# A change to a kernel

A Trainium2 kernel in Tile for eight cores. Each change is traced through the code before it is run; then its result is given, and at the end why.

## The inputs

From the reference program:

~~~python
kernel_name = 'mk_seq_postln_d1_jaxref_r4_ab91af'
_drawn_inputs = setup_float32
def setup_float32(seed: int=0):
    np.random.seed(seed)
    _w = jnp.asarray
    def _L0_attn_setup():
        import jax, jax.numpy as jnp
        import numpy as np
        H, HKV, HD = (16, 4, 128)
        def _rope(x, cos, sin):
            xr = x.reshape(*x.shape[:-1], HD // 2, 2)
            a, b = (xr[..., 0], xr[..., 1])
            c = cos[None, :, None, :]
            s = sin[None, :, None, :]
            return jnp.stack([a * c - b * s, a * s + b * c], axis=-1).reshape(x.shape)
        key = jax.random.key(0)
        ks = jax.random.split(key, 5)
        B, T, C = (2, 512, 512)
        std = 0.02
        return {'x': jax.random.normal(ks[0], (B, T, C), jnp.float32), 'Wq': jax.random.normal(ks[1], (C, H * HD), jnp.float32) * std, 'bq': jnp.zeros((H * HD,), jnp.float32), 'Wk': jax.random.normal(ks[2], (C, HKV * HD), jnp.float32) * std, 'bk': jnp.zeros((HKV * HD,), jnp.float32), 'Wv': jax.random.normal(ks[3], (C, HKV * HD), jnp.float32) * std, 'bv': jnp.zeros((HKV * HD,), jnp.float32), 'Wo': jax.random.normal(ks[4], (H * HD, C), jnp.float32) * std, 'bo': jnp.zeros((C,), jnp.float32)}
    _L0_attn_in = _L0_attn_setup()
    def _L0_ffn_setup():
        import jax, jax.numpy as jnp
        import numpy as np
        TOP_K = 8
        CAPACITY = 256
        key = jax.random.key(0)
        k1, k2, k3, k4 = jax.random.split(key, 4)
        B, S, H, E, I = (2, 256, 512, 64, 192)
        hidden_states = jax.random.normal(k1, (B, S, H), dtype=jnp.float32)
        router_weight = jax.random.normal(k2, (E, H), dtype=jnp.float32) * 0.02
        gate_up_proj = jax.random.normal(k3, (E, H, 2 * I), dtype=jnp.float32) * 0.02
        down_proj = jax.random.normal(k4, (E, I, H), dtype=jnp.float32) * 0.02
        return {'hidden_states': hidden_states, 'router_weight': router_weight, 'gate_up_proj': gate_up_proj, 'down_proj': down_proj}
    _L0_ffn_in = _L0_ffn_setup()
    _d = {'L0_attn_x': _L0_attn_in['x'], 'L0_attn_Wq': _L0_attn_in['Wq'], 'L0_attn_bq': _L0_attn_in['bq'], 'L0_attn_Wk': _L0_attn_in['Wk'], 'L0_attn_bk': _L0_attn_in['bk'], 'L0_attn_Wv': _L0_attn_in['Wv'], 'L0_attn_bv': _L0_attn_in['bv'], 'L0_attn_Wo': _L0_attn_in['Wo'], 'L0_attn_bo': _L0_attn_in['bo'], 'L0_ffn_router_weight': _L0_ffn_in['router_weight'], 'L0_ffn_gate_up_proj': _L0_ffn_in['gate_up_proj'], 'L0_ffn_down_proj': _L0_ffn_in['down_proj']}
    _x0 = _d['L0_attn_x']
    _d['L0_attn_x'] = jax.random.normal(jax.random.fold_in(jax.random.key(0), 1), (1, 2048, 512), dtype=_x0.dtype)
    del _x0
    return _d
def setup_float32(seed=0):
    import zlib
    import numpy as np
    out = dict(_drawn_inputs(seed))
    spreads = {'L0_attn_bq': (0.0, 0.8),
     'L0_attn_bk': (0.0, 0.8),
     'L0_attn_bv': (0.0, 0.1),
     'L0_attn_bo': (0.0, 0.1)}
    factors = {'L0_attn_Wq': 3.572,
     'L0_attn_Wk': 3.514,
     'L0_ffn_router_weight': 5.471,
     'L0_ffn_gate_up_proj': 4.936,
     'L0_ffn_down_proj': 4.934}
    for name, (base, spread) in spreads.items():
        noise = np.random.default_rng([zlib.crc32(name.encode()), seed]).standard_normal(out[name].shape)
        drawn = base * np.exp(spread * noise) if base else spread * noise
        out[name] = jnp.asarray(drawn.astype(out[name].dtype))
    for name, factor in factors.items():
        out[name] = (out[name] * factor).astype(out[name].dtype)
    return out
def setup_inputs():
    return {k: jnp.asarray(v).astype(jnp.bfloat16) for k, v in setup_float32(0).items()}
~~~

## The kernel

This version passes the check below.

~~~python
import contextlib
import ml_dtypes
import numpy as np
import concourse.bass as bass
from concourse import mybir
BF = mybir.dt.bfloat16
F32 = mybir.dt.float32
I32 = mybir.dt.int32
U32 = mybir.dt.uint32
FR = mybir.dt.float32r
KM = 64.0
A = mybir.ActivationFunctionType
O = mybir.AluOpType
X = mybir.AxisListType.X
G8 = [list(range(8))]
T, C, NB = 2048, 512, 16
def input_shard_spec():
    return {
        "L0_attn_Wk": (None, ("core_a", "core_b")),
        "L0_attn_bk": (("core_a", "core_b"),),
        "L0_attn_Wv": (None, ("core_a", "core_b")),
        "L0_attn_bv": (("core_a", "core_b"),),
        "L0_attn_Wq": (None, "hbm"),
        "L0_attn_bq": ("hbm",),
        "L0_ffn_gate_up_proj": (("core_a", "core_b", "hbm"), None, None),
        "L0_ffn_down_proj": (("core_a", "core_b", "hbm"), None, None),
    }
CONST = {}
def _consts():
    bf = ml_dtypes.bfloat16
    p = np.arange(128)
    cols = {}
    cols["ident"] = np.eye(128)
    cols["ustrict"] = (p[:, None] < p[None, :]).astype(float)
    cols["ones"] = np.ones((128, 128))
    cols["iota1"] = np.tile(np.arange(16.0)[None], (128, 1))
    cols["iota2"] = np.tile(np.arange(16.0)[None] + 1, (128, 1))
    cols["diag"] = (p[:, None] // 16 == np.arange(8)[None]).astype(float)
    cols["delta"] = (p[:, None] % 16 == np.arange(16)[None]).astype(float)
    b = np.arange(16)
    cols["bidx"] = np.tile(1.0 + b[None].astype(float), (128, 1))
    cols["diagx"] = np.tile(np.repeat(cols["diag"], 16, 1), (1, 3))
    cols["neg"] = np.where(p[:, None] > p[None, :], -1e30, 0.0)
    off, out = {}, []
    pos = 0
    for k, v in cols.items():
        off[k] = (pos, v.shape[1])
        out.append(v)
        pos += v.shape[1]
    packed = np.concatenate(out, 1).astype(bf)
    pf = np.zeros((128, 2), np.float32)
    pf[:, 0] = p
    pf[:, 1] = 2048 + p
    d = np.arange(128)
    theta = (1.0 / 10000.0 ** (np.arange(0, 128, 2, dtype=np.float32) / np.float32(128))).astype(np.float32)
    fr = (np.arange(T, dtype=np.float32)[:, None] * theta[None, :]).astype(np.float32)
    cos = np.cos(fr.astype(np.float64)).T[d // 2]
    sin = np.sin(fr.astype(np.float64)).T[d // 2] * np.where(d % 2 == 0, -1.0, 1.0)[:, None]
    tab = np.stack([cos, sin], 1).astype(np.float32)
    tab = tab.reshape(128, 2, 4, 512).transpose(2, 0, 1, 3)
    return off, packed, pf, tab
def kernel(tc, ins, outs):
    nc = tc.nc
    off, packed, pf, tab = _consts()
    c_packed = nc.inline_tensor(packed, name="c_packed")
    c_pf = nc.inline_tensor(pf, name="c_pf")
    c_tab = nc.inline_tensor(np.ascontiguousarray(tab.reshape(4 * 128, 1024)), name="c_tab")
    c_idf = nc.inline_tensor(np.eye(128, dtype=np.float32), name="c_idf")
    x_d = ins["L0_attn_x"][0]
    out_d = outs[0][0]
    pid = nc.partition_id()
    x1_d = nc.dram_tensor("x1_d", [T, C], BF)
    y_d = nc.dram_tensor("y_d", [T + 128, C], BF)
    with tc.sbuf_pool(name="cst", bufs=1) as cst, tc.sbuf_pool(name="wk", bufs=2) as wk:
        def T1(shape, dt, name, tag=None):
            return cst.tile(shape, dt, name=name, tag=tag or name)
        cp = T1([128, packed.shape[1]], BF, "cp")
        nc.scalar.dma_start(out=cp[:], in_=c_packed[:, :])
        x_sb = T1([128, NB, C], BF, "x_sb", tag="big0")
        xv = x_d.rearrange("(b p) c -> p b c", p=128)
        tab_sb = T1([128, 4, 2, 512], F32, "tab_sb", tag="big1")
        def cc(k):
            return cp[:, off[k][0]:off[k][0] + off[k][1]]
        ident = cc("ident")
        j = pid // 2
        wq = T1([128, 4, 2, 128], BF, "wq")
        wqv = ins["L0_attn_Wq"].rearrange("(a p) n -> p a n", p=128)
        wk_sb = T1([128, 4, 128], BF, "wk_sb")
        wv_sb = T1([128, 4, 128], BF, "wv_sb")
        bqk = T1([128, 3], BF, "bqk")
        bv = T1([128, 128], BF, "bv")
        idf = T1([128, 128], F32, "idf")
        bo = T1([128, C], BF, "bo")
        pfs = T1([128, 2], F32, "pfs")
        rw = T1([64, C], BF, "rw")
        xo = T1([128, 2, C], BF, "xo")
        zt = T1([128, C], BF, "zt")
        def load_x(i):
            nc.sync.dma_start(out=x_sb[:, 4 * i:4 * i + 4, :], in_=xv[:, 4 * i:4 * i + 4, :])
        def load_tab(i):
            nc.sync.dma_start(out=tab_sb[:, i], in_=c_tab[128 * i:128 * i + 128, :].rearrange("p (s t) -> p s t", s=2))
        load_x(0)
        nc.scalar.dma_start(out=wk_sb[:], in_=ins["L0_attn_Wk"].rearrange("(a p) n -> p a n", p=128))
        with nc.allow_non_contiguous_dma(reason="bias columns"):
            nc.scalar.dma_start(out=bqk[:, 2:3], in_=ins["L0_attn_bk"][:].rearrange("(p o) -> p o", o=1))
            for i in range(2):
                nc.scalar.dma_start(out=bqk[:, i:i + 1], in_=ins["L0_attn_bq"][bass.ds(j * 128 + 512 * i, 128)].rearrange("(p o) -> p o", o=1))
        load_tab(0)
        for i in range(2):
            nc.scalar.dma_start(out=wq[:, :, i, :], in_=wqv[:, :, bass.ds(j * 128 + 512 * i, 128)])
        nc.scalar.dma_start(out=wv_sb[:], in_=ins["L0_attn_Wv"].rearrange("(a p) n -> p a n", p=128))
        bqkf = T1([128, 3], F32, "bqkf")
        nc.vector.tensor_copy(bqkf[:, 0:2], bqk[:, 0:2])
        nc.vector.tensor_scalar(bqkf[:, 2:3], bqk[:, 2:3], KM, None, op0=O.mult)
        nc.scalar.dma_start(out=bv[:], in_=ins["L0_attn_bv"][:].rearrange("(o n) -> o n", o=1).to_broadcast([128, 128]))
        nc.scalar.dma_start(out=idf[:], in_=c_idf[:, :])
        nc.gpsimd.memset(zt[:], 0.0)
        zd = y_d[:, :].rearrange("(a p) c -> p a c", p=128)
        for i in range(1, 4):
            load_x(i)
            load_tab(i)
        wo = T1([128, 16, C], FR, "wo")
        wov = ins["L0_attn_Wo"].rearrange("(h p) n -> p h n", p=128)
        for h in range(0, 16, 4):
            nc.gpsimd.dma_start(out=wo[:, h:h + 4, :], in_=wov[:, h:h + 4, :])
        nc.sync.dma_start(out=bo[:], in_=ins["L0_attn_bo"][:].rearrange("(o n) -> o n", o=1).to_broadcast([128, C]))
        nc.sync.dma_start(out=pfs[:], in_=c_pf[:, :])
        nc.sync.dma_start(out=rw[:], in_=ins["L0_ffn_router_weight"][:, :])
        for c in range(2):
            nc.sync.dma_start(out=xo[:, c, :], in_=x_d[bass.ds(pid * 128 + 1024 * c, 128), :])
        nc.sync.dma_start(out=zd, in_=zt[:].unsqueeze(1).to_broadcast([128, 17, C]))
        es = contextlib.ExitStack()
        at = es.enter_context(tc.sbuf_pool(name="at", bufs=2))
        xT = T1([128, 4, T], BF, "xT", tag="big2")
        kk = T1([128, 2, T], FR, "kk")
        vr = T1([128, NB, 128], FR, "vr")
        ones32 = T1([128, 128], F32, "ones32")
        nc.vector.memset(ones32[:], 1.0)
        onesr = T1([128, 128], FR, "onesr")
        nc.vector.tensor_copy(onesr[:], ones32[:])
        mone = T1([128, 1], F32, "mone")
        nc.gpsimd.memset(mone[:], -1.0)
        osend = {}
        D = T1([128, 2, 3, 16], F32, "D")
        wrT = T1([128, 4, 64], FR, "wrT")
        xb = T1([128, 2, C], F32, "xb")
        x1 = T1([128, 2, C], F32, "x1")
        x1b = T1([128, 2, C], BF, "x1b")
        msend = T1([128, 2, 8, 2, 8], BF, "msend")
        mrecv = T1([128, 2, 8, 16], BF, "mrecv")
        mhalf = T1([128, 1], F32, "mhalf")
        nc.vector.memset(mhalf[:], -0.5)
        SWAP = [i ^ 1 for i in range(32)]
        with tc.psum_pool(name="psS", bufs=2) as psS, tc.psum_pool(name="psV", bufs=2) as psV, tc.psum_pool(name="psM", bufs=2) as psM:
            def transpose_x(g):
                ps = psM.tile([128, 4, 256], BF, name="mi")
                for bb in range(2):
                    for a in range(4):
                        nc.tensor.transpose(ps[:, a, bb * 128:bb * 128 + 128], x_sb[:, 2 * g + bb, a * 128:a * 128 + 128], ident)
                if g % 2 == 0:
                    nc.vector.tensor_copy(xT[:, :, g * 256:g * 256 + 256], ps[:])
                else:
                    nc.scalar.copy(xT[:, :, g * 256:g * 256 + 256], ps[:])
            def proj(n, s):
                ps = psM.tile([128, 512], F32, name="mi")
                for a in range(4):
                    w = wq[:, a, s, :] if s < 2 else wk_sb[:, a, :]
                    nc.tensor.matmul(ps[:], lhsT=w, rhs=xT[:, a, n * 512:n * 512 + 512], start=(a == 0), stop=(a == 3))
                raw = at.tile([128, 512], F32, name="raw")
                nc.scalar.activation(raw[:], ps[:], A.Identity, bias=bqkf[:, s:s + 1], scale=1.0 if s < 2 else KM)
                sw = at.tile([128, 512], F32, name="sw")
                nc.vector.stream_shuffle(sw[:].bitcast(U32), raw[:].bitcast(U32), SWAP)
                nc.gpsimd.tensor_tensor(out=raw[:], in0=raw[:], in1=tab_sb[:, n, 0], op=O.mult)
                nc.vector.tensor_tensor(out=sw[:], in0=sw[:], in1=tab_sb[:, n, 1], op=O.mult)
                nc.vector.tensor_tensor(out=raw[:], in0=raw[:], in1=sw[:], op=O.add)
                if s < 2:
                    aa = at.tile([128, 2, 512], FR, name="aa", bufs=3)
                    nc.scalar.activation(aa[:, 0], raw[:], A.Copy, scale=1.0 - 1.0 / KM)
                    nc.vector.tensor_tensor(out=aa[:, 1], in0=raw[:], in1=aa[:, 0], op=O.subtract)
                    return aa
                b1 = kk[:, 0, n * 512:n * 512 + 512]
                nc.scalar.activation(b1, raw[:], A.Copy, scale=1.0 / KM)
                nc.vector.scalar_tensor_tensor(kk[:, 1, n * 512:n * 512 + 512], b1, -(KM - 1.0), raw[:], op0=O.mult, op1=O.add)
            def projv(n):
                ps = psM.tile([128, 4, 128], F32, name="mi")
                for t in range(4):
                    for a in range(4):
                        nc.tensor.matmul(ps[:, t, :], lhsT=xT[:, a, n * 512 + t * 128:n * 512 + t * 128 + 128], rhs=wv_sb[:, a, :], start=(a == 0), stop=(a == 3))
                nc.vector.tensor_tensor(out=vr[:, 4 * n:4 * n + 4, :], in0=ps[:], in1=bv[:].unsqueeze(1).to_broadcast([128, 4, 128]), op=O.add)
            def attn(n, i, aa, fillers):
                if (n // 2, i) not in osend:
                    osend[n // 2, i] = T1([128, 8, 128], FR, f"osend{n // 2}{i}", tag=f"osend{i}")
                os = osend[n // 2, i]
                pv = psV.tile([128, 512], F32, name="pv")
                acc = at.tile([128, 2, 512], F32, name="acc", tag="acc", bufs=2)
                accr = at.tile([128, 2, 512], FR, name="accr", bufs=1)
                nc.gpsimd.memset(acc[:, 1, 0:128], 0.0)
                ng = 2 * n + 2
                groups = [(4 * n, 4 * n + 1), (4 * n + 2, 4 * n + 3)] + [(2 * g, 2 * g + 1) for g in range(2 * n)]
                def scores(g):
                    s = psS.tile([128, 2, 512], F32, name="s")
                    p = at.tile([128, 2, 512], FR, name="p", bufs=3)
                    for jj, kc in enumerate(groups[g]):
                        lo = max(0, kc - 4 * n) * 128
                        for u in range(2):
                            nc.tensor.matmul(s[:, jj, lo:512], lhsT=kk[:, u, kc * 128:kc * 128 + 128], rhs=aa[:, u, lo:512], start=(u == 0), stop=(u == 1 and kc < 4 * n), skip_group_check=True)
                        if kc >= 4 * n:
                            nc.tensor.matmul(s[:, jj, lo:lo + 128], lhsT=ident, rhs=cc("neg"), start=False, stop=True, skip_group_check=True)
                    if g >= 2:
                        nc.scalar.activation(p[:], s[:], A.Exp, scale=0.25)
                    else:
                        for jj, kc in enumerate(groups[g]):
                            lo = (kc - 4 * n) * 128
                            nc.scalar.activation(p[:, jj, lo:512], s[:, jj, lo:512], A.Exp, scale=0.25)
                    return p
                def pvmm(g, p):
                    for jj, kc in enumerate(groups[g]):
                        lo = max(0, kc - 4 * n) * 128
                        nc.tensor.matmul(pv[:, lo:512], lhsT=vr[:, kc, :], rhs=p[:, jj, lo:512], start=(g == 0 and jj == 0), stop=(g == ng - 1 and jj == 1), skip_group_check=True)
                    last = accr if g == ng - 1 else acc
                    if g == 0:
                        nc.vector.tensor_copy(acc[:, 0, :], p[:, 0, :])
                        nc.vector.tensor_copy(acc[:, 1, 128:512], p[:, 1, 128:512])
                    elif g == 1:
                        nc.vector.tensor_tensor(out=acc[:, 0, 256:512], in0=acc[:, 0, 256:512], in1=p[:, 0, 256:512], op=O.add)
                        nc.vector.tensor_tensor(out=acc[:, 1, 384:512], in0=acc[:, 1, 384:512], in1=p[:, 1, 384:512], op=O.add)
                        if last is accr:
                            nc.vector.tensor_copy(accr[:], acc[:])
                    else:
                        nc.vector.tensor_tensor(out=last[:], in0=acc[:], in1=p[:], op=O.add)
                ps_ = [scores(0), scores(1)]
                for g in range(2, ng):
                    ps_.append(scores(g))
                    pvmm(g - 2, ps_[g - 2])
                    if fillers:
                        fillers.pop(0)()
                for g in range(ng - 2, ng):
                    pvmm(g, ps_[g])
                    if fillers and n == 0:
                        fillers.pop(0)()
                while fillers:
                    fillers.pop(0)()
                def fin1():
                    lp = psM.tile([128, 4, 2], F32, name="mi")
                    for t in range(4):
                        for jj in range(2):
                            nc.tensor.matmul(lp[:, t, :], lhsT=accr[:, jj, t * 128:t * 128 + 128], rhs=onesr[:, 0:2], start=(jj == 0), stop=(jj == 1))
                    rl = at.tile([128, 4], F32, name="rl")
                    nc.vector.reciprocal(rl[:].unsqueeze(2), lp[:, :, 0:1])
                    rr = at.tile([128, 4], FR, name="rr")
                    nc.vector.tensor_copy(rr[:], rl[:])
                    nc.vector.tensor_tensor(out=rl[:], in0=rl[:], in1=rr[:], op=O.subtract)
                    rd = at.tile([128, 2, 4, 128], FR, name="rd", tag="acc", bufs=2)
                    idb = idf[:].unsqueeze(1).to_broadcast([128, 4, 128])
                    nc.gpsimd.tensor_tensor(out=rd[:, 1], in0=idb, in1=rl[:].unsqueeze(2).to_broadcast([128, 4, 128]), op=O.mult)
                    nc.vector.tensor_tensor(out=rd[:, 0], in0=idb, in1=rr[:].unsqueeze(2).to_broadcast([128, 4, 128]), op=O.mult)
                    st["rd"] = rd
                def fin2():
                    rd = st.pop("rd")
                    lb = psM.tile([128, 512], F32, name="mi")
                    for u in range(2):
                        nc.tensor.matmul(lb[:], lhsT=onesr[:], rhs=rd[:, u].rearrange("p t q -> p (t q)"), start=(u == 0), stop=(u == 1))
                    ls = at.tile([128, 512], F32, name="ls", tag="raw")
                    nc.scalar.copy(ls[:], lb[:])
                    nc.vector.tensor_tensor(out=os[:, (4 * n) % 8:(4 * n) % 8 + 4, :], in0=pv[:].rearrange("p (t q) -> p t q", t=4), in1=ls[:].rearrange("p (t q) -> p t q", t=4), op=O.mult)
                return [fin1, fin2]
            def setup_misc():
                ps = psM.tile([128, 4, 64], BF, name="mi")
                for a in range(4):
                    nc.tensor.transpose(ps[:, a, :], rw[:, a * 128:a * 128 + 128], ident[0:64, 0:64])
                nc.vector.tensor_copy(wrT[:], ps[:])
                nc.gpsimd.tensor_tensor(out=xb[:], in0=xo[:], in1=bo[:].unsqueeze(1).to_broadcast([128, 2, C]), op=O.add)
            def layernorm(dst, src):
                st = wk.tile([128, 6], F32, name="bst")
                nc.vector.bn_stats(st[:], src)
                mv = wk.tile([128, 2], F32, name="bmv")
                nc.vector.bn_aggr(mv[:], st[:])
                rs = wk.tile([128, 1], F32, name="brs")
                nc.vector.tensor_scalar(mv[:, 1:2], mv[:, 1:2], 1e-5, None, op0=O.add)
                nc.gpsimd.tensor_tensor(out=rs[:], in0=mv[:, 1:2], in1=mhalf[:], op=O.pow)
                nc.vector.tensor_scalar(dst, src, mv[:, 0:1], rs[:], op0=O.subtract, op1=O.mult)
            def exch(c, i):
                orv = T1([128, 8, 128], FR, f"orecv{c}{i}", tag=f"orecv{i}")
                with tc.collective(replica_groups=G8, shared_outs=[orv[:]], sems=1) as col:
                    inc = col.remote_dma_broadcast_einops(orv[:], osend[c, i][:], remote_sem=col.sems[0], rearrange="R p S f -> S p R f")
                    col.wait_inc(col.sems[0], inc, acquire=[orv[:]])
                osend[c, i, "r"] = orv
            def oproj(c, i):
                orv = osend[c, i, "r"]
                ps = psM.tile([128, 512], F32, name="mi")
                for r in range(8):
                    h = 8 * (r % 2) + 4 * i + r // 2
                    nc.tensor.matmul(ps[:], lhsT=orv[:, r, :], rhs=wo[:, h, :], start=(r == 0), stop=(r == 7))
                xp = xb[:, c, :]
                nc.vector.tensor_tensor(out=xp, in0=ps[:], in1=xb[:, c, :], op=O.add)
            def post(c):
                layernorm(x1[:, c, :], xb[:, c, :])
                nc.scalar.copy(x1b[:, c, :], x1[:, c, :])
                xdst = x1_d[c * 1024:(c + 1) * 1024, :]
                with tc.collective(replica_groups=G8, shared_outs=[mrecv[:, c], xdst], sems=2) as col:
                    inc1 = col.remote_dma_broadcast_einops(xdst, x1b[:, c, :], remote_sem=col.sems[1], repeat="R p f -> S (R p) f")
                    router(c)
                    inc0 = col.remote_dma_broadcast_einops(mrecv[:, c], msend[:, c].rearrange("p s k e -> p s (k e)"), remote_sem=col.sems[0], rearrange="R p S f -> S p R f")
                    col.wait_inc(col.sems[0], inc0, acquire=[mrecv[:, c]])
                    col.wait_inc(col.sems[1], inc1, acquire=[xdst])
            def router(c):
                ps = psM.tile([128, 4, 128], F32, name="mi")
                for a in range(4):
                    nc.tensor.transpose(ps[:, a, :], x1[:, c, a * 128:a * 128 + 128], idf[:])
                x1T = at.tile([128, 2, 4, 128], FR, name="x1T", tag="p", bufs=3)
                nc.scalar.copy(x1T[:, 0], ps[:])
                nc.vector.tensor_tensor(out=x1T[:, 1], in0=ps[:], in1=x1T[:, 0], op=O.subtract)
                psl = psM.tile([128, 64], F32, name="mi")
                for a in range(4):
                    for u in range(2):
                        nc.tensor.matmul(psl[:], lhsT=x1T[:, u, a, :], rhs=wrT[:, a, :], start=(a == 0 and u == 0), stop=(a == 3 and u == 1))
                lg = wk.tile([128, 64], F32, name="lg")
                nc.vector.tensor_copy(lg[:], psl[:])
                mx = wk.tile([128, 8], F32, name="mx")
                nc.vector.max(mx[:], lg[:])
                rep = wk.tile([128, 64], F32, name="rep")
                nc.vector.match_replace(rep[:], mx[:], lg[:], -3.0e38)
                msk = wk.tile([128, 64], F32, name="msk")
                nc.vector.tensor_tensor(out=msk[:], in0=rep[:], in1=lg[:], op=O.not_equal)
                nmx = wk.tile([128, 1], F32, name="nmx")
                nc.vector.tensor_scalar(nmx[:], mx[:, 0:1], -1.0, None, op0=O.mult)
                ex = wk.tile([128, 64], F32, name="ex")
                nc.scalar.activation(ex[:], lg[:], A.Exp, bias=nmx[:])
                sm = wk.tile([128, 1], F32, name="sm")
                wex = wk.tile([128, 64], F32, name="wex")
                nc.vector.scalar_tensor_tensor(wex[:], ex[:], 1.0, msk[:], op0=O.mult, op1=O.mult, accum_out=sm[:])
                rsm = wk.tile([128, 1], F32, name="rsm")
                nc.vector.reciprocal(rsm[:], sm[:])
                nc.vector.tensor_copy(msend[:, c, :, 0, :], msk[:].rearrange("p (s e) -> p s e", s=8))
                nc.vector.tensor_scalar(msend[:, c, :, 1, :], wex[:].rearrange("p (s e) -> p s e", s=8), rsm[:], None, op0=O.mult)
            def route(c):
                psP = psM.tile([128, 8, 8], F32, name="mi")
                def M(u, n):
                    return mrecv[:, u // 8, u % 8:u % 8 + n, 0:8]
                nc.tensor.matmul(psP[:], lhsT=cc("ustrict"), rhs=M(8 * c, 8), start=True, stop=False, skip_group_check=True)
                ops = []
                for d in range(1, 8 * c + 8):
                    lo = max(8 * c, d)
                    s0, s1 = lo - d, 8 * c + 8 - d
                    cuts = sorted({s0, s1} | ({8} if s0 < 8 < s1 else set()))
                    for u, v in zip(cuts[:-1], cuts[1:]):
                        ops.append((u + d - 8 * c, u, v - u))
                for q, (o0, u, n) in enumerate(ops):
                    nc.tensor.matmul(psP[:, o0:o0 + n, :], lhsT=cc("ones"), rhs=M(u, n), start=False, stop=(q == len(ops) - 1), skip_group_check=True)
                pi = wk.tile([128, 64], I32, name="pi")
                nc.vector.tensor_copy(pi[:], psP[:].rearrange("p b e -> p (b e)"))
                ii = wk.tile([128, 64], I32, name="ii")
                nc.vector.tensor_single_scalar(ii[:], pi[:], 15, O.bitwise_and)
                ji = wk.tile([128, 64], I32, name="ji")
                nc.vector.tensor_single_scalar(ji[:], pi[:], 4, O.arith_shift_right)
                ib = wk.tile([128, 64], BF, name="ib")
                nc.scalar.copy(ib[:], ii[:])
                jb = wk.tile([128, 64], BF, name="jb")
                nc.vector.scalar_tensor_tensor(jb[:].rearrange("p (b e) -> p b e", b=8), ji[:].rearrange("p (b e) -> p b e", b=8), 1.0, mrecv[:, c, :, 0:8], op0=O.add, op1=O.mult)
                R = wk.tile([128, 3, 64, 16], BF, name="R", bufs=1)
                occ = R[:, 2]
                nc.vector.tensor_tensor(out=occ, in0=jb[:].unsqueeze(2).to_broadcast([128, 64, 16]), in1=cc("iota2").unsqueeze(1).to_broadcast([128, 64, 16]), op=O.is_equal)
                ohi = wk.tile([128, 64, 16], BF, name="ohi", bufs=1)
                nc.vector.tensor_tensor(out=ohi[:], in0=ib[:].unsqueeze(2).to_broadcast([128, 64, 16]), in1=cc("iota1").unsqueeze(1).to_broadcast([128, 64, 16]), op=O.is_equal)
                nc.gpsimd.tensor_tensor(out=R[:, 1].rearrange("p (b e) j -> p b (e j)", b=8), in0=occ.rearrange("p (b e) j -> p b (e j)", b=8), in1=cc("bidx")[:, 8 * c:8 * c + 8].unsqueeze(2).to_broadcast([128, 8, 128]), op=O.mult)
                nc.vector.tensor_scalar(R[:, 0], occ, pfs[:, 0:1], None, op0=O.mult)
                nc.vector.tensor_tensor(out=occ.rearrange("p (b e) j -> p b e j", b=8), in0=occ.rearrange("p (b e) j -> p b e j", b=8), in1=mrecv[:, c, :, 8:16].unsqueeze(3).to_broadcast([128, 8, 8, 16]), op=O.mult)
                psD = psM.tile([128, 3, 128], F32, name="mi")
                for b in range(8):
                    nc.tensor.matmul(psD[:], lhsT=ohi[:, 8 * b:8 * b + 8, :].rearrange("p e i -> p (e i)"), rhs=R[:, :, 8 * b:8 * b + 8, :].rearrange("p q e j -> p q (e j)"), start=(b == 0), stop=(b == 7))
                Dm = wk.tile([128, 3, 8, 16], F32, name="Dm", bufs=1)
                nc.vector.tensor_tensor(out=Dm[:].rearrange("p q e j -> p (q e j)"), in0=psD[:].rearrange("p q n -> p (q n)"), in1=cc("diagx"), op=O.mult)
                nc.vector.tensor_reduce(out=D[:, c], in_=Dm[:].rearrange("p q e j -> p q j e"), axis=X, op=O.add)
            def load_experts():
                wl = {}
                wgu0 = T1([128, 4, 4, 384], BF, "wgu0", tag="kk")
                wgu1 = T1([128, 4, 4, 384], BF, "wgu1", tag="big1")
                wd = T1([128, 2, 8, C], BF, "wd", tag="big2")
                for e in range(8):
                    nc.sync.dma_start(out=(wgu0, wgu1)[e // 4][:, e % 4], in_=ins["L0_ffn_gate_up_proj"][e].rearrange("(a p) f -> p a f", p=128))
                nc.sync.dma_start(out=wd[:, 0], in_=ins["L0_ffn_down_proj"][:, 0:128, :].rearrange("e p f -> p e f"))
                nc.sync.dma_start(out=wd[0:64, 1], in_=ins["L0_ffn_down_proj"][:, 128:192, :].rearrange("e p f -> p e f"))
                return wgu0, wgu1, wd
            st = {}
            def prj(n, i):
                st[n, i] = proj(n, i)
            def trans(n):
                transpose_x(2 * n)
                transpose_x(2 * n + 1)
            trans(0)
            proj(0, 2)
            prj(0, 0)
            projv(0)
            prj(0, 1)
            fin = []
            for n in range(4):
                nxt = []
                if n < 3:
                    nxt = [lambda n=n: trans(n + 1), lambda n=n: proj(n + 1, 2), lambda n=n: projv(n + 1), lambda n=n: prj(n + 1, 0)]
                if n == 3:
                    nxt = [lambda: oproj(0, 0), lambda: oproj(0, 1), lambda: post(0)]
                fin = attn(n, 0, st[n, 0], fin + nxt)
                nxt = []
                if n < 3:
                    nxt = [lambda n=n: prj(n + 1, 1)]
                if n == 0:
                    nxt.append(setup_misc)
                if n == 2:
                    nxt = nxt + [lambda: exch(0, 0), lambda: exch(0, 1)]
                if n == 3:
                    nxt = [lambda: exch(1, 0), lambda: route(0), lambda: oproj(1, 0)]
                fin = attn(n, 1, st[n, 1], fin + nxt)
            for fn in fin:
                fn()
            wgu0, wgu1, wd = load_experts()
            exch(1, 1)
            oproj(1, 1)
            post(1)
            route(1)
            L = wk.tile([128, 48, 16], BF, name="L", bufs=1)
            Ds = wk.tile([128, 48], F32, name="Ds")
            nc.vector.tensor_tensor(out=Ds[:], in0=D[:, 0].rearrange("p q j -> p (q j)"), in1=D[:, 1].rearrange("p q j -> p (q j)"), op=O.add)
            nc.vector.tensor_tensor(out=L[:], in0=Ds[:].unsqueeze(2).to_broadcast([128, 48, 16]), in1=cc("delta").unsqueeze(1).to_broadcast([128, 48, 16]), op=O.mult)
            psI = psM.tile([128, 3, 2, 8], F32, name="mi")
            for q in (1, 0, 2):
                for jh in range(2):
                    nc.tensor.matmul(psI[:, q, jh, :], lhsT=L[:, q * 16 + jh * 8:q * 16 + jh * 8 + 8, :].rearrange("p j i -> p (j i)"), rhs=cc("diag"), start=True, stop=True)
            idxg = T1([128, 2, 8], I32, "idxg")
            idxs = T1([128, 2, 8], I32, "idxs")
            wS = T1([128, 2, 8], F32, "wS")
            I3 = wk.tile([128, 3, 16], F32, name="I3")
            nc.vector.tensor_copy(I3[:], psI[:].rearrange("p q h e -> p q (h e)"))
            b0 = wk.tile([128, 16], F32, name="b0")
            nc.vector.tensor_scalar(b0[:], I3[:, 1, :], 1.0, 0.0, op0=O.subtract, op1=O.max)
            tok = wk.tile([128, 16], F32, name="tok")
            nc.vector.scalar_tensor_tensor(tok[:], b0[:], 128.0, I3[:, 0, :], op0=O.mult, op1=O.add)
            nc.vector.tensor_copy(idxg[:].rearrange("p h e -> p (h e)"), tok[:])
            t2 = wk.tile([128, 16], F32, name="t2")
            nc.vector.tensor_scalar(t2[:], I3[:, 1, :], 0.5, pfs[:, 1:2], op0=O.is_lt, op1=O.mult)
            nc.vector.tensor_tensor(out=tok[:], in0=t2[:], in1=tok[:], op=O.add)
            nc.vector.tensor_copy(idxs[:].rearrange("p h e -> p (h e)"), tok[:])
            nc.vector.tensor_copy(wS[:].rearrange("p h e -> p (h e)"), I3[:, 2, :])
        es.close()
        ex = es.enter_context(tc.sbuf_pool(name="ex", bufs=2))
        with tc.psum_pool(name="psE", bufs=2) as psE:
            for e in range(8):
                xeT = ex.tile([128, 4, 256], BF, name="xeT")
                pst = psE.tile([128, 4, 256], BF, name="pst")
                for jh in range(2):
                    xg = ex.tile([128, C], BF, name="xg", bufs=4)
                    nc.gpsimd.indirect_dma_start(out=xg[:], out_offset=None, in_=x1_d[:, :], in_offset=bass.IndirectOffsetOnAxis(ap=idxg[:, jh, e:e + 1].bitcast(U32), axis=0))
                    for a in range(4):
                        nc.tensor.transpose(pst[:, a, jh * 128:jh * 128 + 128], xg[:, a * 128:a * 128 + 128], ident)
                nc.vector.tensor_copy(xeT[:], pst[:])
                pg0 = psE.tile([128, 2, 256], F32, name="pg0")
                pg1 = psE.tile([64, 2, 256], F32, name="pg1")
                for dst, f0, m in ((pg0[:, 0, :], 0, 128), (pg0[:, 1, :], 192, 128), (pg1[:, 0, :], 128, 64), (pg1[:, 1, :], 320, 64)):
                    for a in range(4):
                        nc.tensor.matmul(dst, lhsT=(wgu0, wgu1)[e // 4][:, e % 4, a, f0:f0 + m], rhs=xeT[:, a, :], start=(a == 0), stop=(a == 3))
                hs0 = ex.tile([128, 256], BF, name="hs0")
                hs1 = ex.tile([64, 256], BF, name="hs1")
                h0 = ex.tile([128, 256], BF, name="h0")
                h1 = ex.tile([64, 256], BF, name="h1")
                nc.scalar.activation(hs0[:], pg0[:, 0, :], A.Silu)
                nc.vector.tensor_tensor(out=h0[:], in0=pg0[:, 1, :], in1=hs0[:], op=O.mult)
                nc.scalar.activation(hs1[:], pg1[:, 0, :], A.Silu)
                nc.vector.tensor_tensor(out=h1[:], in0=pg1[:, 1, :], in1=hs1[:], op=O.mult)
                for jh in range(2):
                    py = psE.tile([128, C], F32, name="py")
                    nc.tensor.matmul(py[:], lhsT=h0[:, jh * 128:jh * 128 + 128], rhs=wd[:, 0, e, :], start=True, stop=False)
                    nc.tensor.matmul(py[:], lhsT=h1[:, jh * 128:jh * 128 + 128], rhs=wd[0:64, 1, e, :], start=False, stop=True)
                    ys = ex.tile([128, C], BF, name="ys", bufs=4)
                    nc.scalar.activation(ys[:], py[:], A.Copy, scale=wS[:, jh, e:e + 1])
                    sc = nc.gpsimd.indirect_dma_start(out=y_d[:, :], out_offset=bass.IndirectOffsetOnAxis(ap=idxs[:, jh, e:e + 1].bitcast(U32), axis=0), in_=ys[:], in_offset=None, compute_op=O.add)
                    if jh == 0:
                        sc0 = sc
                    else:
                        tc.declare_no_dep(sc.ins, sc0.ins, reason="slots of one expert hold different tokens; empty slots go to a trash row each")
        with tc.psum_pool(name="psF", bufs=2) as psF:
            yr = T1([128, 2, 8, C], BF, "yr", tag="big0")
            oall = T1([128, 2, 8, C], BF, "oall", tag="big2")
            with tc.collective(replica_groups=G8, shared_outs=[yr[:]], sems=2) as col:
                for c in range(2):
                    inc = col.remote_dma_broadcast_einops(yr[:, c], y_d[c * 1024:(c + 1) * 1024, :], remote_sem=col.sems[c], rearrange="R (S p) f -> S p R f")
                for c in range(2):
                    col.wait_inc(col.sems[c], inc, acquire=[yr[:, c]])
            ob = ex.tile([128, 2, C], BF, name="ob")
            for c in range(2):
                ps = psF.tile([128, C], F32, name="psy")
                for r in range(8):
                    nc.tensor.matmul(ps[:], lhsT=ident, rhs=yr[:, c, r, :], start=(r == 0), stop=(r == 7))
                z = ex.tile([128, C], F32, name="z", tag="f32row")
                nc.vector.tensor_tensor(out=z[:], in0=ps[:], in1=x1[:, c, :], op=O.add)
                st = ex.tile([128, 6], F32, name="bst")
                nc.vector.bn_stats(st[:], z[:])
                mv = ex.tile([128, 2], F32, name="bmv")
                nc.vector.bn_aggr(mv[:], st[:])
                rs = ex.tile([128, 1], F32, name="brs")
                nc.vector.tensor_scalar(mv[:, 1:2], mv[:, 1:2], 1e-5, None, op0=O.add)
                nc.gpsimd.tensor_tensor(out=rs[:], in0=mv[:, 1:2], in1=mhalf[:], op=O.pow)
                nc.vector.tensor_scalar(ob[:, c, :], z[:], mv[:, 0:1], rs[:], op0=O.subtract, op1=O.mult)
            with tc.collective(replica_groups=G8, shared_outs=[oall[:]], sems=2) as col:
                for c in range(2):
                    inc = col.remote_dma_broadcast_einops(oall[:, c], ob[:, c, :], remote_sem=col.sems[c], repeat="R p f -> S p R f")
                for c in range(2):
                    col.wait_inc(col.sems[c], inc, acquire=[oall[:, c]])
            for c in range(2):
                eng = nc.sync if c == 0 else nc.scalar
                eng.dma_start(out=out_d[c * 1024:(c + 1) * 1024, :].rearrange("(r p) f -> p r f", p=128), in_=oall[:, c])
        es.close()
~~~

## The check

Each version is built for the chip and then run in the instruction-level simulator with its race detector on. The run must end, and the outputs must be finite and agree with the reference within bounds. A version can fail by a data race, a semaphore race, a deadlock, NaN or inf, wrong values, a read of memory that it has not written, or a refusal by the build. The simulator fills memory that was never written with NaN and refuses most reads of bytes that still belong to an earlier tile. Tile gives a tile its slot at its first write; tiles of one tag take their slots in the order in which the code first writes them, while other ready work may be reordered; a deadlock over slots is found when the kernel is built. The race detector takes semaphore waits and drains, with what follows from them, as order. Queue order serves between TensorE's matmuls and transposes, except in the row-tile case below; on another engine it does not order a compute instruction's write after an earlier compute instruction's read, whatever the distance. It also counts as data races, when nothing orders them, two engines on one PSUM bank and 32-partition quadrant, reads included; two matmuls from different row tiles of one tiling mode into one bank and quadrant; and two Pool instructions in which different Q7 cores both read or both write the same 16 partitions, the cores being counted from each operand's start partition. A wait on an engine's compute instruction covers its earlier compute instructions. Most reads of SBUF or PSUM bytes last written under another tensor's name are refused, padding included.

## Change 1, to the kernel above

~~~diff
--- before.py
+++ after.py
@@ -105,30 +105,31 @@
             nc.scalar.dma_start(out=bqk[:, 2:3], in_=ins["L0_attn_bk"][:].rearrange("(p o) -> p o", o=1))
             for i in range(2):
                 nc.scalar.dma_start(out=bqk[:, i:i + 1], in_=ins["L0_attn_bq"][bass.ds(j * 128 + 512 * i, 128)].rearrange("(p o) -> p o", o=1))
-        load_tab(0)
         for i in range(2):
             nc.scalar.dma_start(out=wq[:, :, i, :], in_=wqv[:, :, bass.ds(j * 128 + 512 * i, 128)])
         nc.scalar.dma_start(out=wv_sb[:], in_=ins["L0_attn_Wv"].rearrange("(a p) n -> p a n", p=128))
+        load_tab(0)
         bqkf = T1([128, 3], F32, "bqkf")
         nc.vector.tensor_copy(bqkf[:, 0:2], bqk[:, 0:2])
         nc.vector.tensor_scalar(bqkf[:, 2:3], bqk[:, 2:3], KM, None, op0=O.mult)
         nc.scalar.dma_start(out=bv[:], in_=ins["L0_attn_bv"][:].rearrange("(o n) -> o n", o=1).to_broadcast([128, 128]))
         nc.scalar.dma_start(out=idf[:], in_=c_idf[:, :])
-        nc.gpsimd.memset(zt[:], 0.0)
-        zd = y_d[:, :].rearrange("(a p) c -> p a c", p=128)
         for i in range(1, 4):
             load_x(i)
             load_tab(i)
-        wo = T1([128, 16, C], FR, "wo")
-        wov = ins["L0_attn_Wo"].rearrange("(h p) n -> p h n", p=128)
-        for h in range(0, 16, 4):
-            nc.gpsimd.dma_start(out=wo[:, h:h + 4, :], in_=wov[:, h:h + 4, :])
         nc.sync.dma_start(out=bo[:], in_=ins["L0_attn_bo"][:].rearrange("(o n) -> o n", o=1).to_broadcast([128, C]))
         nc.sync.dma_start(out=pfs[:], in_=c_pf[:, :])
         nc.sync.dma_start(out=rw[:], in_=ins["L0_ffn_router_weight"][:, :])
         for c in range(2):
             nc.sync.dma_start(out=xo[:, c, :], in_=x_d[bass.ds(pid * 128 + 1024 * c, 128), :])
-        nc.sync.dma_start(out=zd, in_=zt[:].unsqueeze(1).to_broadcast([128, 17, C]))
+        wo = T1([128, 16, C], FR, "wo")
+        def late_loads():
+            wov = ins["L0_attn_Wo"].rearrange("(h p) n -> p h n", p=128)
+            for h in range(0, 16, 4):
+                nc.vector.tensor_copy(wo[:, h:h + 4, 0:1], xT[:, 0:4, 1024:1025])
+                nc.gpsimd.dma_start(out=wo[:, h:h + 4, :], in_=wov[:, h:h + 4, :])
+            nc.vector.tensor_scalar(zt[:], xT[:, 0, 1024:1536], 0.0, None, op0=O.mult)
+            nc.sync.dma_start(out=y_d[:, :].rearrange("(a p) c -> p a c", p=128), in_=zt[:].unsqueeze(1).to_broadcast([128, 17, C]))
         es = contextlib.ExitStack()
         at = es.enter_context(tc.sbuf_pool(name="at", bufs=2))
         xT = T1([128, 4, T], BF, "xT", tag="big2")
@@ -144,7 +145,7 @@
         D = T1([128, 2, 3, 16], F32, "D")
         wrT = T1([128, 4, 64], FR, "wrT")
         xb = T1([128, 2, C], F32, "xb")
-        x1 = T1([128, 2, C], F32, "x1")
+        x1 = xb
         x1b = T1([128, 2, C], BF, "x1b")
         msend = T1([128, 2, 8, 2, 8], BF, "msend")
         mrecv = T1([128, 2, 8, 16], BF, "mrecv")
@@ -157,10 +158,7 @@
                 for bb in range(2):
                     for a in range(4):
                         nc.tensor.transpose(ps[:, a, bb * 128:bb * 128 + 128], x_sb[:, 2 * g + bb, a * 128:a * 128 + 128], ident)
-                if g % 2 == 0:
-                    nc.vector.tensor_copy(xT[:, :, g * 256:g * 256 + 256], ps[:])
-                else:
-                    nc.scalar.copy(xT[:, :, g * 256:g * 256 + 256], ps[:])
+                nc.scalar.copy(xT[:, :, g * 256:g * 256 + 256], ps[:])
             def proj(n, s):
                 ps = psM.tile([128, 512], F32, name="mi")
                 for a in range(4):
@@ -172,7 +170,7 @@
                 nc.vector.stream_shuffle(sw[:].bitcast(U32), raw[:].bitcast(U32), SWAP)
                 nc.gpsimd.tensor_tensor(out=raw[:], in0=raw[:], in1=tab_sb[:, n, 0], op=O.mult)
                 nc.vector.tensor_tensor(out=sw[:], in0=sw[:], in1=tab_sb[:, n, 1], op=O.mult)
-                nc.vector.tensor_tensor(out=raw[:], in0=raw[:], in1=sw[:], op=O.add)
+                nc.gpsimd.tensor_tensor(out=raw[:], in0=raw[:], in1=sw[:], op=O.add)
                 if s < 2:
                     aa = at.tile([128, 2, 512], FR, name="aa", bufs=3)
                     nc.scalar.activation(aa[:, 0], raw[:], A.Copy, scale=1.0 - 1.0 / KM)
@@ -196,6 +194,9 @@
                 accr = at.tile([128, 2, 512], FR, name="accr", bufs=1)
                 nc.gpsimd.memset(acc[:, 1, 0:128], 0.0)
                 ng = 2 * n + 2
+                pool_g = list(range(2, ng - 1, 2)) if n >= 2 else []
+                if pool_g:
+                    accp = at.tile([128, 2, 512], FR, name="accp", bufs=1)
                 groups = [(4 * n, 4 * n + 1), (4 * n + 2, 4 * n + 3)] + [(2 * g, 2 * g + 1) for g in range(2 * n)]
                 def scores(g):
                     s = psS.tile([128, 2, 512], F32, name="s")
@@ -226,6 +227,11 @@
                         nc.vector.tensor_tensor(out=acc[:, 1, 384:512], in0=acc[:, 1, 384:512], in1=p[:, 1, 384:512], op=O.add)
                         if last is accr:
                             nc.vector.tensor_copy(accr[:], acc[:])
+                    elif g in pool_g:
+                        if g == 2:
+                            nc.gpsimd.tensor_copy(accp[:], p[:])
+                        else:
+                            nc.gpsimd.tensor_tensor(out=accp[:], in0=accp[:], in1=p[:], op=O.add)
                     else:
                         nc.vector.tensor_tensor(out=last[:], in0=acc[:], in1=p[:], op=O.add)
                 ps_ = [scores(0), scores(1)]
@@ -243,8 +249,9 @@
                 def fin1():
                     lp = psM.tile([128, 4, 2], F32, name="mi")
                     for t in range(4):
-                        for jj in range(2):
-                            nc.tensor.matmul(lp[:, t, :], lhsT=accr[:, jj, t * 128:t * 128 + 128], rhs=onesr[:, 0:2], start=(jj == 0), stop=(jj == 1))
+                        srcs = [accr[:, 0], accr[:, 1]] + ([accp[:, 0], accp[:, 1]] if pool_g else [])
+                        for q, sa in enumerate(srcs):
+                            nc.tensor.matmul(lp[:, t, :], lhsT=sa[:, t * 128:t * 128 + 128], rhs=onesr[:, 0:2], start=(q == 0), stop=(q == len(srcs) - 1))
                     rl = at.tile([128, 4], F32, name="rl")
                     nc.vector.reciprocal(rl[:].unsqueeze(2), lp[:, :, 0:1])
                     rr = at.tile([128, 4], FR, name="rr")
@@ -253,7 +260,7 @@
                     rd = at.tile([128, 2, 4, 128], FR, name="rd", tag="acc", bufs=2)
                     idb = idf[:].unsqueeze(1).to_broadcast([128, 4, 128])
                     nc.gpsimd.tensor_tensor(out=rd[:, 1], in0=idb, in1=rl[:].unsqueeze(2).to_broadcast([128, 4, 128]), op=O.mult)
-                    nc.vector.tensor_tensor(out=rd[:, 0], in0=idb, in1=rr[:].unsqueeze(2).to_broadcast([128, 4, 128]), op=O.mult)
+                    nc.gpsimd.tensor_tensor(out=rd[:, 0], in0=idb, in1=rr[:].unsqueeze(2).to_broadcast([128, 4, 128]), op=O.mult)
                     st["rd"] = rd
                 def fin2():
                     rd = st.pop("rd")
@@ -371,16 +378,18 @@
                 Dm = wk.tile([128, 3, 8, 16], F32, name="Dm", bufs=1)
                 nc.vector.tensor_tensor(out=Dm[:].rearrange("p q e j -> p (q e j)"), in0=psD[:].rearrange("p q n -> p (q n)"), in1=cc("diagx"), op=O.mult)
                 nc.vector.tensor_reduce(out=D[:, c], in_=Dm[:].rearrange("p q e j -> p q j e"), axis=X, op=O.add)
-            def load_experts():
-                wl = {}
-                wgu0 = T1([128, 4, 4, 384], BF, "wgu0", tag="kk")
-                wgu1 = T1([128, 4, 4, 384], BF, "wgu1", tag="big1")
-                wd = T1([128, 2, 8, C], BF, "wd", tag="big2")
-                for e in range(8):
-                    nc.sync.dma_start(out=(wgu0, wgu1)[e // 4][:, e % 4], in_=ins["L0_ffn_gate_up_proj"][e].rearrange("(a p) f -> p a f", p=128))
-                nc.sync.dma_start(out=wd[:, 0], in_=ins["L0_ffn_down_proj"][:, 0:128, :].rearrange("e p f -> p e f"))
-                nc.sync.dma_start(out=wd[0:64, 1], in_=ins["L0_ffn_down_proj"][:, 128:192, :].rearrange("e p f -> p e f"))
-                return wgu0, wgu1, wd
+            def load_experts(part):
+                if part == 0:
+                    wgu1 = T1([128, 4, 4, 384], BF, "wgu1", tag="big1")
+                    wd = T1([128, 2, 8, C], BF, "wd", tag="big2")
+                    st["wgu"], st["wd"] = [None, wgu1], wd
+                    for k in range(2):
+                        nc.sync.dma_start(out=wd[64 - 64 * k:128 - 64 * k, 0], in_=ins["L0_ffn_down_proj"][:, 64 * k:64 * k + 64, :].rearrange("e p f -> p e f"))
+                    nc.sync.dma_start(out=wd[64:128, 1], in_=ins["L0_ffn_down_proj"][:, 128:192, :].rearrange("e p f -> p e f"))
+                else:
+                    st["wgu"][0] = T1([128, 4, 4, 384], BF, "wgu0", tag="kk")
+                for e in range(4):
+                    nc.sync.dma_start(out=st["wgu"][1 - part][:, e], in_=ins["L0_ffn_gate_up_proj"][e + 4 - 4 * part].rearrange("(a p) f -> p a f", p=128))
             st = {}
             def prj(n, i):
                 st[n, i] = proj(n, i)
@@ -405,14 +414,16 @@
                     nxt = [lambda n=n: prj(n + 1, 1)]
                 if n == 0:
                     nxt.append(setup_misc)
+                if n == 1:
+                    nxt.append(late_loads)
                 if n == 2:
                     nxt = nxt + [lambda: exch(0, 0), lambda: exch(0, 1)]
                 if n == 3:
-                    nxt = [lambda: exch(1, 0), lambda: route(0), lambda: oproj(1, 0)]
+                    nxt = [lambda: load_experts(0), lambda: exch(1, 0), lambda: route(0), lambda: oproj(1, 0)]
                 fin = attn(n, 1, st[n, 1], fin + nxt)
             for fn in fin:
                 fn()
-            wgu0, wgu1, wd = load_experts()
+            load_experts(1)
             exch(1, 1)
             oproj(1, 1)
             post(1)
@@ -443,7 +454,7 @@
         es.close()
         ex = es.enter_context(tc.sbuf_pool(name="ex", bufs=2))
         with tc.psum_pool(name="psE", bufs=2) as psE:
-            for e in range(8):
+            for e in (4, 5, 6, 7, 0, 1, 2, 3):
                 xeT = ex.tile([128, 4, 256], BF, name="xeT")
                 pst = psE.tile([128, 4, 256], BF, name="pst")
                 for jh in range(2):
@@ -453,22 +464,24 @@
                         nc.tensor.transpose(pst[:, a, jh * 128:jh * 128 + 128], xg[:, a * 128:a * 128 + 128], ident)
                 nc.vector.tensor_copy(xeT[:], pst[:])
                 pg0 = psE.tile([128, 2, 256], F32, name="pg0")
-                pg1 = psE.tile([64, 2, 256], F32, name="pg1")
-                for dst, f0, m in ((pg0[:, 0, :], 0, 128), (pg0[:, 1, :], 192, 128), (pg1[:, 0, :], 128, 64), (pg1[:, 1, :], 320, 64)):
+                pg1 = psE.tile([128, 256], F32, name="pg1")
+                w = st["wgu"][e // 4][:, e % 4]
+                for dst, f in ((pg0[:, 0, :], 0), (pg0[:, 1, :], 128), (pg1[:], 256)):
                     for a in range(4):
-                        nc.tensor.matmul(dst, lhsT=(wgu0, wgu1)[e // 4][:, e % 4, a, f0:f0 + m], rhs=xeT[:, a, :], start=(a == 0), stop=(a == 3))
-                hs0 = ex.tile([128, 256], BF, name="hs0")
-                hs1 = ex.tile([64, 256], BF, name="hs1")
+                        nc.tensor.matmul(dst, lhsT=w[:, a, f:f + 128], rhs=xeT[:, a, :], start=(a == 0), stop=(a == 3))
+                hs = ex.tile([128, 2, 256], BF, name="hs")
                 h0 = ex.tile([128, 256], BF, name="h0")
-                h1 = ex.tile([64, 256], BF, name="h1")
-                nc.scalar.activation(hs0[:], pg0[:, 0, :], A.Silu)
-                nc.vector.tensor_tensor(out=h0[:], in0=pg0[:, 1, :], in1=hs0[:], op=O.mult)
-                nc.scalar.activation(hs1[:], pg1[:, 0, :], A.Silu)
-                nc.vector.tensor_tensor(out=h1[:], in0=pg1[:, 1, :], in1=hs1[:], op=O.mult)
+                h1 = ex.tile([128, 256], BF, name="h1")
+                nc.scalar.activation(hs[64:128, 0], pg0[0:64, 0, :], A.Silu)
+                nc.vector.tensor_tensor(out=h0[64:128, :], in0=pg0[64:128, 1, :], in1=hs[64:128, 0], op=O.mult)
+                nc.scalar.activation(hs[0:64, 0], pg0[64:128, 0, :], A.Silu)
+                nc.vector.tensor_tensor(out=h0[0:64, :], in0=pg1[0:64, :], in1=hs[0:64, 0], op=O.mult)
+                nc.scalar.activation(hs[64:128, 1], pg0[0:64, 1, :], A.Silu)
+                nc.vector.tensor_tensor(out=h1[64:128, :], in0=pg1[64:128, :], in1=hs[64:128, 1], op=O.mult)
                 for jh in range(2):
                     py = psE.tile([128, C], F32, name="py")
-                    nc.tensor.matmul(py[:], lhsT=h0[:, jh * 128:jh * 128 + 128], rhs=wd[:, 0, e, :], start=True, stop=False)
-                    nc.tensor.matmul(py[:], lhsT=h1[:, jh * 128:jh * 128 + 128], rhs=wd[0:64, 1, e, :], start=False, stop=True)
+                    nc.tensor.matmul(py[:], lhsT=h0[:, jh * 128:jh * 128 + 128], rhs=st["wd"][:, 0, e, :], start=True, stop=False)
+                    nc.tensor.matmul(py[:], lhsT=h1[64:128, jh * 128:jh * 128 + 128], rhs=st["wd"][64:128, 1, e, :], start=False, stop=True)
                     ys = ex.tile([128, C], BF, name="ys", bufs=4)
                     nc.scalar.activation(ys[:], py[:], A.Copy, scale=wS[:, jh, e:e + 1])
                     sc = nc.gpsimd.indirect_dma_start(out=y_d[:, :], out_offset=bass.IndirectOffsetOnAxis(ap=idxs[:, jh, e:e + 1].bitcast(U32), axis=0), in_=ys[:], in_offset=None, compute_op=O.add)
@@ -499,11 +512,10 @@
                 nc.vector.tensor_scalar(mv[:, 1:2], mv[:, 1:2], 1e-5, None, op0=O.add)
                 nc.gpsimd.tensor_tensor(out=rs[:], in0=mv[:, 1:2], in1=mhalf[:], op=O.pow)
                 nc.vector.tensor_scalar(ob[:, c, :], z[:], mv[:, 0:1], rs[:], op0=O.subtract, op1=O.mult)
-            with tc.collective(replica_groups=G8, shared_outs=[oall[:]], sems=2) as col:
-                for c in range(2):
-                    inc = col.remote_dma_broadcast_einops(oall[:, c], ob[:, c, :], remote_sem=col.sems[c], repeat="R p f -> S p R f")
-                for c in range(2):
-                    col.wait_inc(col.sems[c], inc, acquire=[oall[:, c]])
+            for c in range(2):
+                with tc.collective(replica_groups=G8, shared_outs=[oall[:, c]], sems=1) as col:
+                    inc = col.remote_dma_broadcast_einops(oall[:, c], ob[:, c, :], remote_sem=col.sems[0], repeat="R p f -> S p R f")
+                    col.wait_inc(col.sems[0], inc, acquire=[oall[:, c]])
             for c in range(2):
                 eng = nc.sync if c == 0 else nc.scalar
                 eng.dma_start(out=out_d[c * 1024:(c + 1) * 1024, :].rearrange("(r p) f -> p r f", p=128), in_=oall[:, c])
~~~

### Trace

1. The hunks, in the diff's order.
 - `load_tab(0)` is issued after the weight loads. The `zt` memset, the `wo` loads and the `y_d` clear move into `late_loads`.
 - `x1 = xb` removes one tile.
 - `transpose_x` copies only on ScalarE. The last add in `proj` moves to Pool.
 - `accp` is a new FR tile (4 KiB, bufs=1) with Pool sums and two more `lp` matmuls per t. `rd[:, 0]` moves to Pool.
 - `load_experts(part)` is split and `wd` rows are rearranged. `late_loads` and `load_experts(0)` become fillers.
 - Experts run 4..7, 0..3. The gate/up product is cut into three 128-column blocks; `hs`, `h0`, `h1` use partition halves.
 - The last collective becomes two, one per `oall[:, c]`.

2. Early loads. `load_tab(0)` still precedes the first `proj`, which reads `tab_sb[:, 0, ...]`. `bqkf` reads only `bqk`, whose DMAs are above it. Nothing moves past a reader.

3. Does `late_loads` read xT before it exists? It is the last filler of attn(1,1). Columns 1024..1535 come from `trans(2)`, g=4 and 5, a filler of attn(1,0). The `wo` pre-write has source [128,4,1] and destination `wo[:, h:h+4, 0:1]`, also [128,4,1]; the cast load then overwrites all 512 columns, a dependency on the same tile. The first `wo` reader, `oproj(0,0)`, is a filler of attn(3,0). `zt` becomes finite x times 0.0, so zero or minus zero, either good as the base of an addition. All 17 blocks of `y_d` are cleared long before the first scatter. Every written byte precedes its reader.

4. `x1 = xb`: is a value lost? For c=0 the order is `setup_misc`, `oproj(0,0)`, `oproj(0,1)`, `post(0)`, and nothing adds to `xb[:, 0]` later. For c=1 both `oproj` calls precede `post(1)`. In `layernorm`, statistics are read first, then `tensor_scalar(dst, src, ...)` runs with identical source and destination patterns. The Trainium skill's VectorE page warns of partial overlap in the two-port mode; here each element is written where it was read, so no half overwrites the other's unread input. The final add reads normalised `x1`, as intended.

5. `proj` on Pool: `raw` and `sw` are fp32 SBUF tiles, legal there. Pool multiplies `raw`, then adds `sw` over the same 128 partitions, so each core keeps its own 16. `sw` comes from VectorE with a tracked dependency.

6. Does the split sum cover each group once?
 - n=0 has ng=2 and n=1 has ng=4; `pool_g` is empty and `srcs` holds two operands.
 - n=2, ng=6: `pool_g`=[2,4]. VectorE takes 0, 1, 3 and then 5 into `accr`.
 - n=3, ng=8: `pool_g`=[2,4,6]. VectorE takes 0, 1, 3, 5 and then 7 into `accr`.
 
 Group 2 initialises all of `accp` by copy, and `p` of g>=2 is full. fin1 sums four operands with start at q=0 and stop at q=3. Each t finishes before the next starts, so a start clears only bits of finished groups.

7. Can `accp` with one slot deadlock? In attn(3,0) it is first written in `pvmm(2,...)`, called at g=4. The old tile's last reader, fin1 of attn(2,1), is the filler popped at the end of g=2. The release stands ahead in code. For `p`, three slots: `scores(g)` follows `pvmm(g-3)`, whose Pool read is part of that release. At the router filler p(g-1) and p(g) are live, leaving one slot for `x1T`. `rd` keeps its tag, and the next `acc` memset is already traced before it. No cycle.

8. Space: cst loses x1, 2·512·4 = 4096 bytes; at gains accp, 4096 bytes. In ex, two 512-byte hs tiles become one of 1024. The total is unchanged.

9. Expert loads. wgu1 takes `big1`, whose `tab_sb` was last read in `prj(3,1)` of attn(2,1). wd takes `big2`, whose xT was last read there too. Both precede `load_experts(0)` in attn(3,1). wgu0 takes `kk` only after the final `fin` calls. Index `1 - part` with expert `e + 4 - 4 * part` gives wgu1 experts 4..7 and wgu0 experts 0..3. Name `st` is still the dictionary in the expert loop; it is rebound only in the psF block.

10. Do the halves pair correctly? Gate is columns 0..191, up is 192..383.
 - pg0[:,0] is gate 0..127. pg0[0:64,1] is gate 128..191, and pg0[64:128,1] is up 0..63.
 - pg1[0:64] is up 64..127, and pg1[64:128] is up 128..191.
 - h0[64:128] = up 0..63 with silu of pg0[0:64,0], gate 0..63; wd[64:128,0] holds rows 0..63 (k=0).
 - h0[0:64] = up 64..127 with gate 64..127; wd[0:64,0] holds rows 64..127.
 - h1[64:128] = up 128..191 with gate 128..191; wd[64:128,1] holds rows 128..191.
 
 The unwritten halves hs[0:64,1], h1[0:64] and wd[0:64,1] have no reader.

11. Legality there. Each VectorE product has one PSUM input, and all operands start at the same partition. ScalarE moves 64 partitions between starts 0 and 64. ScalarE and VectorE both read pg0; Tile serialises same-bank pairs of two engines within a tensor. Banks: pst, pg0, pg1, py, two each, make 8.

12. Does the row-64 matmul race with its partner in `py`? The first has K=128, the second K=64 at rows 64..127. The check counts different row tiles of one tiling mode. These are two modes, and every K=64 matmul in this loop uses row tile 64. Operands share start 64.

13. Last exchange. Each collective has its own semaphore, its own wait for `inc` and its own `oall[:, c]`. The first write to `oall` needs wd released, and wd's last reader is the expert loop. The output DMA for each c reads what its wait acquired. Each `ob[:, c]` is complete before its own send. The reordered experts change only the order of bf16 additions; pairs of scatters still belong to one expert.

14. Weighing. No fault was found in any hunk. The riskiest new access is the one-slot `accp`, read on TensorE after Pool writes; it is closed by fin1 being popped at g=2, before `pvmm(2,...)` at g=4. Next is the half-swapped expert layout, closed by the `wd[64 - 64 * k:128 - 64 * k, 0]` load. A builder objection to a Pool operand or a shifted partition start remains a small risk. The forecast is a pass.

Verdict before the run: it passes the check (chance of passing: 86 in 100).

### Result

The version passed the check.

## Why change 1 passed

A near version read memory that it had not written, or went out of bounds:

~~~text
concourse.bass_interp.WorkerFailure: Worker process crashed during simulation: 1 (exit code 1), 2 (exit code 1), 3 (exit code 1), 4 (exit code 1), 5 (exit code 1), 6 (exit code 1), 7 (exit code 1), 8 (exit code 1)
Worker 1 raised RuntimeError: Attempt to read data for sbuf tensor xT_151 (id: 22) accessed memory that's uninitialized
(The other workers' errors are in this exception's `raised`, and on stderr.)
~~~

From that version to this one:

~~~diff
--- before.py
+++ after.py
@@ -129,5 +129,5 @@
                 nc.vector.tensor_copy(wo[:, h:h + 4, 0:1], xT[:, 0:4, 1024:1025])
                 nc.gpsimd.dma_start(out=wo[:, h:h + 4, :], in_=wov[:, h:h + 4, :])
-            nc.vector.tensor_scalar(zt[:], xT[:, 0, 1536:2048], 0.0, None, op0=O.mult)
+            nc.vector.tensor_scalar(zt[:], xT[:, 0, 1024:1536], 0.0, None, op0=O.mult)
             nc.sync.dma_start(out=y_d[:, :].rearrange("(a p) c -> p a c", p=128), in_=zt[:].unsqueeze(1).to_broadcast([128, 17, C]))
         es = contextlib.ExitStack()
~~~

The easiest place to break was the source that ties `late_loads` to progress through the sequence. It reads xT columns 1024 to 1535 in `nc.vector.tensor_scalar(zt[:], xT[:, 0, 1024:1536], 0.0, None, op0=O.mult)`, and column 1024 in the four `wo` pre-writes.

`late_loads` is the last filler of attn(1,1). By then `trans(2)`, a filler of attn(1,0), has copied g=4 (1024..1279) and g=5 (1280..1535). Columns 1536..2047 come from `trans(3)`, which stands only among the fillers of attn(2,0), later in the code.

Tile takes dependencies from earlier-traced writes, so a read of `xT[:, 0, 1536:2048]` has no producer to wait for. The near version made that read, and its message says `xT_151` was read uninitialized. Multiplying by 0.0 does not help: the bytes are still read. Nothing else in its code differed, so the message pins the cause to that window. The deciding rule, that memory must be written before it is read, comes from the message and the stated check; which columns are written comes from the code. What leftover SBUF data would do on a chip was not run.

The trace in hindsight. The forecast was right. Step 3 decided it: it placed `late_loads` as the last filler of attn(1,1), named g=4 and 5 as writers of 1024..1535 and matched them to the read. Step 14 ranked the one-slot `accp` above this window, yet the closing line for `accp` also holds: in attn(3,0) fin1 is popped at g=2 and `pvmm(2,...)` comes at g=4. The pass settles step 14's doubt about a builder objection to a Pool operand or a shifted partition start, for the build and simulator only.

To carry over. When work is deferred into a filler list and uses a slice of a progressively filled tile as its trigger, check that every column it reads is produced by a filler traced earlier, even if the value is multiplied by zero.
